# A change to a kernel

A Trainium2 kernel in raw Bass. Each change is traced through the code before it is run; then its result is given, and at the end why.

## The inputs

From the reference program:

~~~python
kernel_name = 'mk_xattn_ffn_d1_seqx_r4_38bf6c'
~~~

The reference program's inputs, by name, type and shape:

~~~text
x: float32 [4, 1024, 256]
ctx_1024: float32 [4, 154, 256]
L0_xattn_Wq: float32 [256, 256]
L0_xattn_Wk: float32 [256, 256]
L0_xattn_Wv: float32 [256, 256]
L0_xattn_Wp: float32 [256, 256]
L0_xattn_bp: float32 [256]
L0_xattn_ln_g: float32 [16]
L0_xattn_ln_b: float32 [16]
L0_ffn_W_gate_router: float32 [256, 8]
L0_ffn_expert_bias: float32 [8]
L0_ffn_Wg: float32 [8, 256, 192]
L0_ffn_Wu: float32 [8, 256, 192]
L0_ffn_Wd: float32 [8, 192, 256]
L0_ffn_Wg_s: float32 [256, 192]
L0_ffn_Wu_s: float32 [256, 192]
L0_ffn_Wd_s: float32 [192, 256]
~~~

## The kernel

This version passes the check below. Parts that the changes do not touch are left out, as marked.

~~~python
from contextlib import ExitStack
import concourse.bass as bass
from concourse import mybir
from concourse.bass import ds
import numpy as np
F32 = mybir.dt.float32
F16 = mybir.dt.float16
I32 = mybir.dt.int32
ALU = mybir.AluOpType
ACT = mybir.ActivationFunctionType
AX = mybir.AxisListType.X
P = 128
B, N, D = 4, 1024, 256
M, H, HD = 154, 16, 16
KC = D // P
GH = 4
G = H // GH
GW = GH * HD
KT = B + 1
R_ = M - P
CH = GH + 1
TT = 2
QH = 512
NB = B * N // QH
UNITS = NB * G
PIECES = B * N // (TT * P)
EARLY = 3
LATE = PIECES - 2
TILES = B * N // P
E, F = 8, 192
FC = 2
FP = F // FC
SLOTS = 2 * TILES + E
ROW = D + 4
SCALE = 8.0 / HD
EPS = 1e-5
GUARD = 64.0
NOWHERE = B * N
SPARE = (SLOTS - 2 * TILES) * P
QUADS = TILES // 4
PARTS = 4
PT = TILES // PARTS
PP = PIECES // PARTS
REGION = B * N + P
NOROW = E * REGION
ROWS = NOROW + SPARE
BIG = 1e30
BASE = 16
def quads(eng, tiles, body):
    body(0)
    with eng.Fori(1, tiles // 4 - 1) as a:
        body(a)
    body(tiles // 4 - 1)
def more(a, tiles):
    return not (isinstance(a, int) and a == tiles // 4 - 1)
def build(nc, x, xT, ctxT, wq, wkv, wp, bp, ln_g, ln_b, centre, ident, ident16, own, wr, wgu, wd, wgu_s, wd_s, e_bias, tri_c, rev_c, reg_c, tok_c, tst_c, fill_c,
          gate_c, x2_cols, sorted_rows, out):
    ctx = ExitStack()
    with ctx:
        def sb(name, shape, dt=F32):
            return ctx.enter_context(nc.sbuf_tensor(name, shape, dt))
        def ps(name, shape, dt=F32):
            return ctx.enter_context(nc.psum_tensor(name, shape, dt))
        def sem(name):
            return ctx.enter_context(nc.semaphore(name))
        def views(memory, *shapes):
            at, out_ = 0, []
            for shape in shapes:
                n_ = int(np.prod(shape))
                v_ = memory[:, at:at + n_]
                if len(shape) == 2:
                    v_ = v_.rearrange("p (a b) -> p a b", a=shape[0])
                if len(shape) == 3:
                    v_ = v_.rearrange("p (a b c) -> p a b c", a=shape[0], b=shape[1])
                out_.append(v_)
                at += n_
            return out_
# ... lines 78 to 89 left out
        XR = sb("XR", [P, TILES, ROW])
        LGT = sb("LGT", [P, PP // 2, P])
# ... lines 92 to 95 left out
        VS = sb("VS", [P, B, H, 2 * HD])
        VR = sb("VR", [P, B, G, GW])
        ON = sb("ON", [P, 2, 2 * HD])
        OR_ = sb("OR", [P, GH, HD])
# ... lines 100 to 103 left out
        OTT = sb("OTT", [P, 3, QH])
# ... lines 105 to 124 left out
        KT_ = scores_in[:, 0:k_words].bitcast(F16).rearrange("p (l g n) -> p l g n", l=2, g=G)
        KR = scores_in[:, k_words:].bitcast(F16).rearrange("p (l g b n) -> p l g b n", l=2, g=G, b=B)
# ... lines 127 to 133 left out
        wgu_sb, wd_sb = views(experts[:, :], (KC, E, 2 * F), (FC, E, D))
        (tri, ones, ebias, rev, region, tokens, ex, sc, sbias, cand, oh1, oh2, cum_a, cum_b, slot, small, carry, total, base, pos_f, pos, wts) = views(
            route[:, :], (P,), (P,), (E,), (E,), (E,), (TILES,), *[(PT, E)] * 9, (8, PT), (E,), (E,), (E,), (2, PT), (2, TILES), (2, PT))
        pos = pos.bitcast(I32)
# ... lines 138 to 152 left out
        bankQ = ps("bankQ", [P, 512])
        bankR = ps("bankR", [P, 512])
        kv_in = sem("kv_in")
        kx_in = sem("kx_in")
# ... lines 157 to 204 left out
        exp_done = sem("exp_done")
        pv_ready = sem("pv_ready")
        pv_norm = sem("pv_norm")
        d_log = sem("d_log")
# ... lines 209 to 213 left out
        o_done = sem("o_done")
# ... lines 215 to 217 left out
        lg_ready = sem("lg_ready")
# ... lines 219 to 221 left out
        placed = sem("placed")
        r_based = sem("r_based")
        spares = sem("spares")
        aside_n = {e_.engine: sem(f"aside{n_}") for n_, e_ in enumerate((nc.sync, nc.scalar, nc.vector, nc.gpsimd))}
# ... lines 226 to 231 left out
        r_tot = sem("r_tot")
        r_sum = sem("r_sum")
        routed = sem("routed")
        scat = [sem(f"scat{i}") for i in range(4)]
# ... lines 236 to 252 left out
        def gate_bank(k):
            return bankS[:, k % 2, :]
        def down_bank(k):
            return bankS[:, 2 + k % 2, 0:D]
        def row_bank(h):
            return (bankV[:, :], bankD[:, :])[h]
# ... lines 259 to 262 left out
        def aside(eng):
            eng.sem_inc(aside_n[eng.engine], 1)
        squares = lambda n: X2T[:, n, :] if n < 2 else nq[:, :, :, :, :].rearrange("p t g j d -> p (t g j d)")
        q_bank = lambda n: bankR[:, :] if n == 1 else bankQ[:, :]
        halves = [(hl, g) for hl in range(2) for g in range(G)]
        turn_bank = [bankS[:, 3, :], bankV[:, :], bankD[:, :]]
# ... lines 269 to 273 left out
        def _(sp):
# ... lines 275 to 289 left out
            for b, (t0, t1) in enumerate(((EARLY * TT, 16), (16, TILES))):
                sp.dma_start(X1[:, t0:t1, :], x_t[:, t0:t1]).then_inc(x_rows[b + 1], 16)
            for dst, src in ((tri, tri_c[0]), (ones, tri_c[1]), (ebias, e_bias.partition_broadcast(P)), (rev, rev_c), (region, reg_c), (carry, reg_c),
                             (tokens, tok_c)):
                sp.dma_start(dst, src).then_inc(r_in, 16)
# ... lines 295 to 297 left out
            def store(m):
                sp.wait_ge(x2t_sb, m + 1)
                sp.dma_start(x2_cols[m], X2T[:, m % 2, :]).then_inc(x2t_st[m % 2], 16)
# ... lines 301 to 309 left out
            def load_shared(a):
                if a == 2:
                    sp.wait_ge(s_gu, 1)
                if a >= 3:
                    sp.wait_ge(s_gu, 3 * a - 3)
                for h in range(2):
                    if a < QUADS - 1:
                        sp.wait_ge(x2t_st[h], 16 * (a + 1))
                    sp.dma_start(xs_of(a)[:, 2 * h:2 * h + 2], x2_cols[2 * a + h].rearrange("p (t c) -> p t c", t=2)).then_inc(s_ld[a % 2], 16)
            out_t = out[0:B * N].rearrange("(t p) d -> p t d", p=P)
            def set_out(a):
                sp.wait_ge(s_yd, 2 * a + 2)
                sp.dma_start(out_t[:, 4 * a:4 * a + 4], X1[:, 4 * a:4 * a + 4]).then_inc(out_set, 16)
            def spare_rows(e):
                at = sp.value_load(spare_at[0:1, e:e + 1], min_val=0, max_val=NOROW - P)
                sp.dma_start(sorted_rows.rearrange("s p r -> (s p) r")[ds(at, P), :], fill_c[0]).then_inc(spare_in, 16)
# ... lines 326 to 329 left out
            store(LATE - 2)
            sp.wait_ge(s_ready, 2 * UNITS)
            load_shared(1)
            sp.wait_ge(pv_ready, UNITS)
            for dst, src in ((tstart, tst_c), (gates_at, gate_c)):
                sp.dma_start(dst, src).then_inc(t_in, 16)
# ... lines 336 to 355 left out
            def load_rows(a):
                for h in range(2):
                    if not isinstance(a, int) or a >= 1:
                        sp.wait_ge(f_xt["e"], 2 * a + (h - 1))
                        sp.wait_ge(e_dst, 2 * a + (h - 1))
                    aside(sp)
                    for k in (2 * h, 2 * h + 1):
                        at = sp.value_load(rowt[0:1, ds(4 * a + k, 1)], min_val=0, max_val=ROWS // P - 1)
                        sp.dma_start(x_row[:, k], sorted_rows[ds(at, 1), :, :].rearrange("o p r -> p (o r)")).then_inc(f_ld["e"][h], 16)
# ... lines 365 to 368 left out
        def _(pool):
            for n in range(EARLY):
                pool.dma_start(early_x[n], xT.rearrange("(k p) t -> p k t", p=P)[:, :, 256 * n:256 * (n + 1)]).then_inc(x_early[n], 16)
            def load(n):
                pool.wait_ge(u_ready, 1 if n == EARLY + 1 else n - 1)
                pool.dma_start(x_in[:, n % 2, :, :], xT.rearrange("(k p) t -> p k t", p=P)[:, :, 256 * n:256 * (n + 1)]).then_inc(x_ld[n % 2], 16)
# ... lines 375 to 410 left out
            def biased(m):
                pool.wait_ge(qv_ready, m + 1)
                pool.tensor_tensor(X1[:, TT * m:TT * m + TT], X1[:, TT * m:TT * m + TT],
                                   bp_sb[:, :].unsqueeze(1).to_broadcast([P, TT, D]), ALU.add).then_inc(bias_done, 1)
            pool.wait_ge(kr_set, GH)
            for b in range(3):
                pool.wait_ge(x_rows[b], 16)
            pool.wait_ge(c_in, 16 * 4)
            for i in range(4):
                at = SPARE // 4 * i
                pool.dma_start(out[B * N + at:B * N + at + SPARE // 4].rearrange("(a p) d -> a p d", p=P), fill_c[2 * i:2 * i + 2, :, 0:D]).then_inc(y_st[i], 16)
            n_scat = [0]
            def scatter(rows, index):
                pool.indirect_dma_start(sorted_rows.rearrange("s p r -> (s p) r"), bass.IndirectOffsetOnAxis(ap=index, axis=0), rows, None,
                                        bounds_check=ROWS - 1, oob_is_err=False).then_inc(scat[n_scat[0] % 4], 16)
                n_scat[0] += 1
            def landed():
                for s in scat:
                    pool.wait_ge(s, 16 * (n_scat[0] // 4))
            def scattered(c, j):
                t, k = PT * c + j // 2, j % 2
                scatter(XR[:, t, :], pos[:, k, t:t + 1])
            for m in range(PIECES):
                biased(m)
                n = m + EARLY + 1
                if m >= 1 and n < PIECES:
                    load(n)
                if m >= PIECES - 5 and m < PIECES - 1:
                    pool.wait_ge(placed, 1)
                    pool.wait_ge(x2_ready, PP)
                    for j in range(4 * (m - PIECES + 5), 4 * (m - PIECES + 6)):
                        pool.wait_ge(pv_ready, UNITS // 2 + 2 + j // 2)
                        scattered(0, j)
            pool.wait_ge(placed, 2)
            pool.wait_ge(x2_ready, 2 * PP)
            for j in range(2 * PT):
                pool.wait_ge(pv_ready, min(UNITS, UNITS - 4 + j // 3))
                scattered(1, j)
            pool.wait_ge(placed, 3)
            pool.wait_ge(x2_ready, 3 * PP)
            for j in range(2 * PT):
                if j % 4 == 0:
                    landed()
                scattered(2, j)
            pool.wait_ge(placed, 4)
            pool.wait_ge(x2_ready, LATE)
            pool.wait_ge(l_x2, len(late))
            for j in range(2 * PT):
                if j % 4 == 0:
                    landed()
                scattered(3, j)
            pool.wait_ge(out_set, 16 * QUADS)
            for k in range(4):
                pool.wait_ge(y_st[k], BASE)
            pool.wait_ge(routed, 1)
            for i in range(SLOTS):
                pool.wait_ge(f_yd["e"], i + 1)
                if i >= 3:
                    pool.wait_ge(y_st[(i - 3) % 4], BASE + 16 * ((i - 3) // 4 + 1))
                for k in range(min(i, 2)):
# ... lines 471 to 473 left out
                pool.indirect_dma_start(out, bass.IndirectOffsetOnAxis(ap=dest[:, i:i + 1], axis=0), y_out[:, i % 4], None,
                                        bounds_check=B * N + SPARE - 1, oob_is_err=True, compute_op=ALU.add).then_inc(y_st[i % 4], 16)
        @block.scalar
        def _(act):
            act.preload_act_table_set("natural_log_exp_and_others")
            def square(n):
                act.wait_ge(u_ready, n + 1)
                if n >= 2:
                    act.wait_ge(qs_ready, n)
                act.activation(squares(n), q_bank(n), ACT.Square).then_inc(sq_ready, 1)
            def root(n):
                act.wait_ge(qv_ready, n + 1)
                if n >= 2:
                    act.wait_ge(qs_ready, n - 1)
                act.activation(qln[:, n % 2], qss[:, n % 2], ACT.Ln).then_inc(act_q, 1)
                act.wait_ge(act_q, n + 1)
                act.activation(qr[:, n % 2], qln[:, n % 2], ACT.Exp, scale=-0.5).then_inc(qr_ready, 1)
            def high(n):
                act.wait_ge(nq_ready, n + 1)
                if n >= 1:
                    act.wait_ge(qt_ready, n)
                act.activation(qs[:, :, :, :, 0, :].rearrange("p t g j d -> p (t g j) d"),
                               nq[:, :, :, :, :].rearrange("p t g j d -> p (t g j) d"), ACT.Copy).then_inc(q_hi, 1)
            def columns_out(n):
                act.wait_ge(qt_ready, n + 1)
                act.activation(qT[:, (n // 2) % 3, :, 256 * (n % 2):256 * (n % 2) + 256],
                               q_bank(n).bitcast(F16).rearrange("p (g t) -> p g t", g=G), ACT.Copy).then_inc(q_done, 1)
            def turned(i):
                hl, g = halves[i]
                act.wait_ge(kt_rd, i + 1)
                act.activation(KT_[:, hl, g, :], turn_bank[i % 3].bitcast(F16)[:, 0:KT * P], ACT.Copy).then_inc(kt_act, 1)
            def value_rows(b2):
                act.wait_ge(v_rd, b2 + 1)
                act.wait_ge(v_zero, 1)
                src = value_bank[b2 % 3].rearrange("p (b h a d) -> p b h a d", b=2, a=2, d=HD)
                dst = VS[:, 2 * b2:2 * b2 + 2].rearrange("p b (h a) d -> p b h a d", a=2)
                for a_ in range(2):
                    act.activation(dst[:, :, :, a_, a_ * HD:(a_ + 1) * HD], src[:, :, :, a_, :], ACT.Copy).then_inc(v_rows, 1)
# ... lines 512 to 545 left out
            def exps(u, chunks):
                n, g = divmod(u, G)
                b = n // 2
                if u == 0 and 0 in chunks:
                    act.wait_ge(guarded, 2)
                if u >= 2 and 0 in chunks:
                    act.wait_ge(pv_ready, u - 1)
                for c in chunks:
                    act.wait_ge(s_ready, 2 * u + (1 if c < GH else 2))
                    act.activation(Pb[:, u % 2, c, :], bankS[:, c % GH, :], ACT.Exp,
                                   bias=bias[:, b, GH * g + c:GH * g + c + 1] if c < GH else biasR[:, b, g:g + 1]).then_inc(exp_done, 1)
            def denominators(u):
                act.wait_ge(pv_ready, u + 2)
                if u >= 2:
                    act.wait_ge(pv_norm, u)
                act.activation(rec[:, 0], bankD[:, :], ACT.Ln).then_inc(d_log, 1)
                act.wait_ge(d_log, u // 2 + 1)
                act.activation(rec[:, 0], rec[:, 0], ACT.Exp, scale=-1.0).then_inc(d_rec, 1)
            def out_root(m):
                act.wait_ge(ov_ready, m + 1)
                act.activation(oln[:, :], omv[:, :, 1], ACT.Ln).then_inc(act_o, 1)
                act.wait_ge(act_o, m + 1)
                act.activation(orr[:, :], oln[:, :], ACT.Exp, scale=-0.5).then_inc(or_ready, 1)
            def out_columns(m):
                act.wait_ge(x2t_ready, m + 1)
                if m >= 2:
                    act.wait_ge(x2t_st[m % 2], 16 * (m // 2))
                act.activation(X2T[:, m % 2, :], bankR[:, :], ACT.Copy).then_inc(x2t_sb, 1)
            def logit_exps(c):
                if c >= 1:
                    act.wait_ge(r_tot, c)
                act.wait_ge(lt_ready, c + 1)
                rows = (bankR if c < PARTS - 1 else bankD)[:, 0:PT * 32].rearrange("p (t e) -> p t e", e=32)
                act.activation(ex, rows[:, :, 0:E], ACT.Exp, scale=-1.0).then_inc(r_exp, 1)
            for n in range(NB):
                for g in range(G):
                    u, pc = G * n + g, q_piece(n, g)
                    if g % 2 == 0:
# ... lines 584 to 591 left out
                        if m >= 0:
                            out_columns(m)
                        c, step = divmod(m, PP)
                        if c >= 1 and step == 0:
                            logit_exps(c - 1)
                        if pc < PIECES:
# ... lines 598 to 609 left out
            def shared_first(a):
                act.wait_ge(s_gu, 3 * a + 1)
                if a >= 1:
                    act.wait_ge(s_h, 2 * a - 1)
                act.activation(gs0, bankS[:, 0, :], ACT.Silu).then_inc(s_si, 1)
            def shared_second(a):
                act.wait_ge(s_gu, 3 * a + 3)
                if a >= 1:
                    act.wait_ge(s_h, 2 * a)
                act.activation(gs1[0:P // 2], bankS[0:P // 2, 2, :], ACT.Silu).then_inc(s_si, 1)
            def shared(a):
                shared_first(a)
                shared_second(a)
            out_root(LATE - 1)
            denominators(UNITS - 2)
            shared_first(0)
            out_columns(LATE - 1)
# ... lines 627 to 632 left out
            def columns(a):
                for h in range(2):
                    act.wait_ge(f_xt["e"], 2 * a + (h + 1))
                    act.activation(x_col[:, 2 * h:2 * h + 2], row_bank(h).rearrange("p (t c) -> p t c", t=2), ACT.Copy) \
                        .then_inc(f_xc["e"], 1)
            def ffn(kind, tiles):
                def gates(a):
                    for k in range(4):
                        act.wait_ge(f_gu[kind], 4 * a + (k + 1))
                        if not isinstance(a, int) or a >= 1:
                            act.wait_ge(f_h[kind], 4 * a + (k - 3))
                        act.activation(act_g[:, k], gate_bank(k)[:, 0:F], ACT.Silu).then_inc(f_si[kind], 1)
                    if more(a, tiles):
                        columns(a + 1)
                return gates
# ... lines 648 to 659 left out
        def _(pe):
            def times_two(bank, width, columns, weights):
                for t in range(TT):
                    for k in range(KC):
                        last = pe.matmul(bank[:, t * width:(t + 1) * width], columns(t, k), weights[:, k, :], start=(k == 0), stop=(k == KC - 1))
                return last
            def turn_two(bank, rows):
                for t in range(TT):
                    for k in range(KC):
                        last = pe.transpose(bank[:, (t * KC + k) * P:(t * KC + k + 1) * P], rows[:, t, k * P:(k + 1) * P], id32[:, :])
                return last
            def values(b2):
                if b2 >= 3:
                    pe.wait_ge(v_rows, 2)
                for b in range(2):
                    for k in range(KC):
                        at = (2 * b2 + b + (1 if b2 >= 2 else 0)) * P
                        last = pe.matmul(value_bank[b2 % 3][:, b * D:(b + 1) * D], c_x[:, k, at:at + P],
                                         wkv_sb[:, k, D:2 * D], start=(k == 0), stop=(k == KC - 1))
                last.then_inc(v_rd, 1)
            def turned_keys(i):
                hl, g = halves[i]
                pe.wait_ge(k_hl, 2 * hl + 2)
                if i >= 3:
                    pe.wait_ge((kt_dve, kt_act)[(i - 3) % 2], (i - 3) // 2 + 1)
                for t in range(KT):
                    last = pe.transpose(turn_bank[i % 3].bitcast(F16)[:, t * P:(t + 1) * P],
                                        khl[:, hl, t, GH * g:GH * g + GH].rearrange("p h a d -> p (h a d)"), id16[:, :])
                last.then_inc(kt_rd, 1)
            def project(n):
                if n < EARLY:
                    pe.wait_ge(x_early[n], 16)
                    xs = early_x[n]
                else:
                    pe.wait_ge(x_ld[n % 2], 16 * ((n - EARLY) // 2 + 1))
                    xs = x_in[:, n % 2]
                if n >= 2:
                    pe.wait_ge(q_done, n if n >= EARLY else 1)
                times_two(q_bank(n), D, lambda t, k: xs[:, k, t * P:(t + 1) * P], wq_sb).then_inc(u_ready, 1)
            def turned_queries(n):
                pe.wait_ge(qs_ready, n + 1)
                for g in range(G):
                    for t in range(TT):
                        last = pe.transpose(q_bank(n).bitcast(F16)[:, g * 256 + t * P:g * 256 + (t + 1) * P],
                                            qs[:, t, g].rearrange("p j a d -> p (j a d)"), id16[:, :])
                last.then_inc(qt_ready, 1)
# ... lines 706 to 755 left out
            def rest_scores(u):
                n, g = divmod(u, G)
                b = n // 2
                q = qT[:, n % 3, g, :]
                if u == 0:
                    pe.wait_ge(kr_set, GH)
                pe.wait_ge(exp_done, CH * u + 1)
                for hl in range(2):
                    last = pe.matmul(bankS[:, 0, :], KR[:, hl, g, b, :], q, start=(hl == 0), stop=(hl == 1))
                last.then_inc(s_ready, 1)
            def weighted(u):
# ... lines 767 to 776 left out
                    for c, (v_at, d_at) in enumerate(at):
                        pe.matmul(bankD[d_at:d_at + 32, :], ON[:, a_, :], Pb[:, u % 2, 2 * c + a_, :], start=(a_ == 0), stop=False)
                for c, (v_at, d_at) in enumerate(at):
                    pe.matmul(bankV[v_at:v_at + 32, :], VR[:, b, g, 32 * c:32 * c + 32], Pb[:, u % 2, GH, :], start=False, stop=True)
                for c, (v_at, d_at) in enumerate(at):
                    last = pe.matmul(bankD[d_at:d_at + 32, :], ones_r[:, 32 * c:32 * c + 32], Pb[:, u % 2, GH, :], start=False, stop=True)
                last.then_inc(pv_ready, 1)
            def out_project(m, bank):
                n = m // 2
                pe.wait_ge(pv_norm, G * n + G)
                return times_two(bank, D, lambda t, k: OTT[:, (2 * n + k) % 3, 256 * (m % 2) + t * P:256 * (m % 2) + (t + 1) * P], wp_sb)
            def logits(bank):
                for k in range(KC):
                    for j in range(2 * TT):
                        last = pe.matmul(bank[32 * j:32 * j + 32, 0:P], wr_sb[:, k, :], X2T[:, j // TT, ((j % TT) * KC + k) * P:((j % TT) * KC + k + 1) * P],
                                         start=(k == 0), stop=(k == KC - 1))
                return last
            def logit_rows(bank):
                for i in range(PP // 2):
                    last = pe.transpose(bank[:, i * P:(i + 1) * P], LGT[:, i, :], id32[:, :])
                last.then_inc(lt_ready, 1)
            def turned_out(m):
                pe.wait_ge(x2_ready, m + 1)
                turn_two(bankR, XR[:, TT * m:TT * m + TT]).then_inc(x2t_ready, 1)
            def counts(c, bank):
                if c == 0:
                    pe.wait_ge(r_in, 16 * 7)
                pe.wait_ge(r_tot, c + 1)
                pe.matmul(bank[:, TT * E:TT * E + E], tri, total, start=True, stop=True)
                pe.matmul(bank[:, TT * E + E:TT * E + 2 * E], ones, total, start=True, stop=True).then_inc(r_sum, 1)
            def routed_out(m):
                pe.wait_ge(x2t_sb, m + 1)
                c, step = divmod(m, PP)
                if m % 2 == 1:
                    logits(bankR).then_inc(lg_ready, 1)
                elif c >= 1 and step == 0:
                    pe.wait_ge(o_done, 2 * c)
                    logit_rows(bankR)
                elif c >= 1:
                    counts(c - 1, bankR)
            for n in range(NB):
                for g in range(G):
                    u, pc = G * n + g, q_piece(n, g)
                    scores(u)
                    if u >= 1:
                        weighted(u - 1)
                    rest_scores(u)
                    if g % 2 == 0:
                        m = 2 * n - 3 + g // 2
                        if m >= 0:
                            turned_out(m)
                        if pc < PIECES:
                            project(pc)
                        if m >= 0:
                            routed_out(m)
                    else:
                        m = 2 * n - 2 + g // 2
                        if m >= 0:
                            c, step = divmod(m - 1, PP)
                            if m % 2 == 0:
                                pe.wait_ge(o_done, m // 2)
                            else:
                                pe.wait_ge(x2t_sb, m)
                                if c >= 1 and step == 0:
                                    pe.wait_ge(r_exp, c)
                                if c >= 1 and step == 2:
                                    pe.wait_ge(r_based, c)
                            out_project(m, bankR).then_inc(y_ready, 1)
                        if pc < PIECES:
                            turned_queries(pc)
            def shared_up(a, c):
                if c == 0:
                    pe.wait_ge(s_ld[a % 2], 32 * (a // 2) + 32)
                if a >= 1:
                    if c == 0:
                        pe.wait_ge(s_si, 2 * a - 1)
                    else:
                        pe.wait_ge(s_h, 2 * a - 2 + c)
                for k in range(KC):
                    last = pe.matmul(bankS[:, c, :], wgus_sb[:, k, c * P:(c + 1) * P], xs_of(a)[:, :, k * P:(k + 1) * P],
                                     start=(k == 0), stop=(k == KC - 1))
                last.then_inc(s_gu, 1)
            def shared_down(a):
                pe.wait_ge(s_h, 2 * a + 2)
                if a >= 1:
                    pe.wait_ge(s_yd, 2 * a)
                banks = (bankS[:, 3, :], bankQ[:, :])
                half = P // 2
                for t in range(2):
                    for r, bank in enumerate(banks):
                        pe.matmul(bank[:, t * D:(t + 1) * D], hs0[:, a % 2, 2 * r + t], wds_sb[:, 0, :], start=True, stop=False)
                    for r, bank in enumerate(banks):
                        rows = slice(half * r, half * r + half)
                        last = pe.matmul(bank[:, t * D:(t + 1) * D], hs1[rows, a % 2, t], wds_sb[rows, 1, :], start=False, stop=True)
                last.then_inc(s_y, 1)
            weighted(UNITS - 1)
            pe.wait_ge(ws_in, 16 * 2)
            shared_up(0, 0)
# ... lines 875 to 891 left out
            pe.wait_ge(o_done, LATE // 2)
            counts(2, bankR)
            def expert(tile):
                return pe.value_load(etile[0:1, ds(tile, 1)], min_val=0, max_val=E - 1)
            def transposes(a, h):
                pe.wait_ge(f_ld["e"][h], 32 * a + 32)
                for t in range(2):
                    for k in range(KC):
                        last = pe.transpose(row_bank(h)[:, (t * KC + k) * P:(t * KC + k + 1) * P], x_row[:, 2 * h + t, k * P:(k + 1) * P], id32[:, :])
                last.then_inc(f_xt["e"], 1)
            def ffn(kind, tiles):
                def four(a):
                    def up(k, e_):
                        if k % 2 == 0:
                            pe.wait_ge(f_xc["e"], 2 * a + (k // 2 + 1))
                        for c in range(KC):
                            rhs = wgu_sb[:, c, ds(e_, 1), :].rearrange("p o f -> p (o f)")
                            last = pe.matmul(gate_bank(k)[:, 0:2 * F], x_col[:, k, c * P:(c + 1) * P], rhs, start=(c == 0), stop=(c == KC - 1))
                        last.then_inc(f_gu[kind], 1)
                    def turn(k):
                        pe.wait_ge(f_h[kind], 4 * a + (k + 1))
                        for c in range(FC):
                            last = pe.transpose((bankQ, bankR)[k % 2][0:FP, c * P:(c + 1) * P], h_in[:, k % 2, c * FP:(c + 1) * FP], id32[:, :])
                        last.then_inc(f_ht[kind], 1)
                    def down(k, e_):
                        pe.wait_ge(f_hc[kind], 4 * a + (k + 1))
                        if k >= 2 or not isinstance(a, int) or a >= 1:
                            pe.wait_ge(f_yd[kind], 4 * a + (k - 1))
                        for c in range(FC):
                            rhs = wd_sb[0:FP, c, ds(e_, 1), :].rearrange("p o d -> p (o d)")
                            last = pe.matmul(down_bank(k), h_col[0:FP, k, c * P:(c + 1) * P], rhs,
                                             start=(c == 0), stop=(c == FC - 1))
                        last.then_inc(f_y[kind], 1)
# ... lines 925 to 941 left out
            def shared(a):
                shared_up(a, 0)
                shared_up(a, 1)
                if a == PARTS - 1:
                    counts(PARTS - 1, late_bank[0])
                shared_down(a - 1)
                shared_up(a, 2)
# ... lines 949 to 957 left out
        def _(dve):
            link_n = [0]
            def link(ins):
                link_n[0] += 1
                ins.then_inc(pre, 1)
                dve.wait_ge(pre, link_n[0])
# ... lines 964 to 987 left out
            def stats(t0, tiles):
                for t in range(tiles):
                    last = dve.bn_stats(xstat[:, t, :], X1[:, t0 + t, :])
                link(last)
                for t in range(tiles):
                    last = dve.bn_aggr(xmv[:, t, :], xstat[:, t, :])
                link(last)
                link(dve.tensor_scalar(qeps[:, 0:tiles], xmv[:, 0:tiles, 1], EPS, EPS, ALU.add, ALU.mult))
            def spreads(n, at):
                dve.wait_ge(sq_ready, n + 1)
                if n >= 2:
                    dve.wait_ge(qr_ready, n - 1)
                link(dve.tensor_reduce(qss[:, n % 2], squares(n).rearrange("p (h d) -> p h d", d=HD), AX, ALU.add))
                for t in range(TT):
                    last = dve.tensor_scalar(qss[:, n % 2, t * H:(t + 1) * H], qss[:, n % 2, t * H:(t + 1) * H], 1.0 / HD,
                                             qeps[:, at + t:at + t + 1], ALU.mult, ALU.add)
                last.then_inc(qv_ready, 1)
            def queries(n):
                dve.wait_ge(qr_ready, n + 1)
                if n >= 1:
                    dve.wait_ge(qs_ready, n)
                nq_h = nq[:, :, :, :, :].rearrange("p t g j d -> p (t g j) d")
                dve.tensor_tensor(nq_h, q_bank(n).rearrange("p (h d) -> p h d", d=HD),
                                  qr[:, n % 2].unsqueeze(2).to_broadcast([P, TT * H, HD]), ALU.mult).then_inc(nq_ready, 1)
                hi, lo = (qs[:, :, :, :, l, :].rearrange("p t g j d -> p (t g j) d") for l in range(2))
                dve.wait_ge(q_hi, n + 1)
                dve.tensor_tensor(lo, nq_h, hi, ALU.subtract).then_inc(qs_ready, 1)
            def turned(i):
                hl, g = halves[i]
                dve.wait_ge(kt_rd, i + 1)
                dve.tensor_copy(KT_[:, hl, g, :], turn_bank[i % 3].bitcast(F16)[:, 0:KT * P]).then_inc(kt_dve, 1)
            def value_rest(b2):
                dve.wait_ge(v_rd, b2 + 3)
                for b in range(2):
                    dve.tensor_tensor(VR[:, 2 * b2 + b].rearrange("p g (j d) -> p g j d", d=HD),
                                      value_bank[(b2 + 2) % 3][:, b * D:(b + 1) * D].rearrange("p (g j d) -> p g j d", g=G, d=HD),
                                      own_sb[:, :].unsqueeze(1).unsqueeze(3).to_broadcast([P, G, GH, HD]), ALU.mult).then_inc(v_rest, 1)
# ... lines 1025 to 1068 left out
            def norm(u):
                n, g = divmod(u, G)
                if u // 2 >= 3:
                    dve.wait_ge(y_ready, 2 * ((u // 2 - 3) // 2) + 2)
                dve.wait_ge(pv_ready, u + 2)
                dve.wait_ge(d_rec, u // 2 + 1)
                link(dve.tensor_tensor(rec[:, 1], bankD[:, :], rec[:, 0], ALU.mult))
                link(dve.scalar_tensor_tensor(out=rec[:, 1], in0=rec[:, 1], scalar=-2.0, in1=rec[:, 0], op0=ALU.add, op1=ALU.mult))
                for at in (0, GW):
                    dve.scalar_tensor_tensor(out=OTT[at:at + GW, (u // 2) % 3, :], in0=bankV[at:at + GW, :], scalar=-1.0,
                                             in1=rec[GW - at:2 * GW - at, 1], op0=ALU.mult, op1=ALU.mult).then_inc(pv_norm, 1)
            def added(m):
                dve.wait_ge(y_ready, m + 1)
                dve.wait_ge(bias_done, m + 1)
                xr = X1[:, TT * m:TT * m + TT]
                link(dve.tensor_tensor(xr, xr, bankR[:, :].rearrange("p (t d) -> p t d", t=TT), ALU.add))
                for t in range(TT):
                    last = dve.bn_stats(ostat[:, t, :], X1[:, TT * m + t])
                link(last)
                for t in range(TT):
                    last = dve.bn_aggr(omv[:, t, :], ostat[:, t, :])
                link(last)
                dve.tensor_scalar(omv[:, :, 1], omv[:, :, 1], EPS, None, ALU.add).then_inc(ov_ready, 1)
            def out_rows(m):
                dve.wait_ge(or_ready, m + 1)
                if m == 0:
                    dve.wait_ge(v_rows, 4)
                for t in range(TT):
                    last = dve.tensor_scalar(XR[:, TT * m + t, 0:D], X1[:, TT * m + t], omv[:, t, 0:1], orr[:, t:t + 1], ALU.subtract, ALU.mult)
                last.then_inc(x2_ready, 1)
            def out_logits(m):
                dve.wait_ge(lg_ready, m // 2 + 1)
                dve.tensor_copy(LGT[:, (m // 2) % 2, :], bankR[:, 0:P]).then_inc(o_done, 1)
            tile_of = lambda a: a.unsqueeze(2).to_broadcast([P, PT, E])
            of_e = lambda a: a.unsqueeze(1).to_broadcast([P, PT, E])
            def scored(c):
                if c == 0:
                    dve.wait_ge(r_in, 16 * 7)
                dve.wait_ge(r_exp, c + 1)
                link(dve.tensor_scalar(ex, ex, 1.0, None, ALU.add))
                link(dve.reciprocal(sc, ex))
                link(dve.tensor_tensor(sbias, sc, of_e(ebias), ALU.add))
            def best(k):
                link(dve.tensor_reduce(small[:, 1], sbias, AX, ALU.max))
                link(dve.tensor_tensor(cand, sbias, tile_of(small[:, 1]), ALU.is_equal))
                link(dve.tensor_tensor(cand, cand, of_e(rev), ALU.mult))
                link(dve.tensor_reduce(small[:, 2 + k], cand, AX, ALU.max))
            def taken(k):
                oh = (oh1, oh2)[k]
                link(dve.tensor_tensor(oh, cand, tile_of(small[:, 2 + k]), ALU.is_equal))
                link(dve.tensor_tensor(cand, oh, sc, ALU.mult))
                link(dve.tensor_reduce(small[:, 4 + k], cand, AX, ALU.add))
                if k == 0:
                    link(dve.scalar_tensor_tensor(out=sbias, in0=oh, scalar=-BIG, in1=sbias, op0=ALU.mult, op1=ALU.add))
            def counted(c):
                link(dve.tensor_tensor(cum_a, oh1, oh2, ALU.add))
                a_, b_ = cum_a, cum_b
                for step_ in (1, 2, 4):
                    dve.tensor_copy(b_[:, 0:step_], a_[:, 0:step_])
                    link(dve.tensor_tensor(b_[:, step_:], a_[:, step_:], a_[:, 0:PT - step_], ALU.add))
                    a_, b_ = b_, a_
                if c >= 1:
                    dve.wait_ge(r_sum, c)
                dve.tensor_copy(total, a_[:, PT - 1, :]).then_inc(r_tot, 1)
            def weights():
                link(dve.tensor_tensor(slot, cum_b, oh1, ALU.subtract))
                link(dve.tensor_tensor(slot, slot, oh2, ALU.subtract))
                link(dve.tensor_tensor(small[:, 6], small[:, 4], small[:, 5], ALU.add))
                link(dve.tensor_scalar(small[:, 6], small[:, 6], 1e-20, None, ALU.add))
                link(dve.reciprocal(small[:, 7], small[:, 6]))
                link(dve.tensor_tensor(wts, small[:, 4:6], small[:, 7].unsqueeze(1).to_broadcast([P, 2, PT]), ALU.mult))
            def sums_of(c, bank):
                dve.wait_ge(r_sum, c + 1)
                link(dve.tensor_tensor(base, carry, bank[:, TT * E:TT * E + E], ALU.add))
                dve.tensor_tensor(carry, carry, bank[:, TT * E + E:TT * E + 2 * E], ALU.add).then_inc(r_based, 1)
            def places_of(c):
                dve.wait_ge(r_based, c + 1)
                link(dve.tensor_tensor(slot, slot, of_e(base), ALU.add))
                for k, oh in enumerate((oh1, oh2)):
                    link(dve.tensor_tensor(cand, slot, oh, ALU.mult))
                    link(dve.tensor_reduce(pos_f[:, k], cand, AX, ALU.add))
                link(dve.tensor_copy(pos[:, :, PT * c:PT * c + PT], pos_f))
                link(dve.tensor_copy(XR[:, PT * c:PT * c + PT, D], tokens[:, PT * c:PT * c + PT]))
                link(dve.tensor_copy(XR[:, PT * c:PT * c + PT, D + 2:D + 4].rearrange("p t k -> p k t"), wts))
                dve.tensor_scalar(XR[:, PT * c:PT * c + PT, D + 1], small[:, 2], -1.0, float(E), ALU.mult, ALU.add).then_inc(placed, 1)
            for n in range(NB):
                for g in range(G):
                    u, pc = G * n + g, q_piece(n, g)
                    if g % 2 == 0:
                        m = 2 * n - 3 + g // 2
                        if pc < PIECES:
                            stats(TT * pc, TT)
                        if m >= 0:
                            out_rows(m)
                        if u >= 2:
                            norm(u - 2)
                        if pc < PIECES:
                            spreads(pc, 0)
                        if m >= 0 and m % 2 == 1:
                            out_logits(m)
                        c, step = divmod(m - PP, PP)
                        if c >= 0 and step == 1:
                            taken(0)
                            best(1)
                        if c >= 0 and step == 2:
                            sums_of(c, bankR)
                            weights()
                    else:
                        m = 2 * n - 2 + g // 2
                        if pc < PIECES:
                            queries(pc)
                        if m >= 0:
                            added(m)
                        c, step = divmod(u // 2 - 7, PP)
                        if c >= 0 and step == 0:
                            scored(c)
                            best(0)
                        if c >= 0 and step == 1:
                            taken(1)
                            counted(c)
                        if c >= 0 and step == 2:
                            places_of(c)
            def moments(k, m):
                dve.wait_ge(l_y, k + 1)
                dve.wait_ge(bias_done, m + 1)
                xr = X1[:, TT * m:TT * m + TT]
                link(dve.tensor_tensor(xr, xr, late_bank[k].rearrange("p (t d) -> p t d", t=TT), ALU.add))
                for t in range(TT):
                    last = dve.bn_stats(ostat[:, t, :], X1[:, TT * m + t])
                link(last)
                for t in range(TT):
                    last = dve.bn_aggr(late_mv[:, k, t, :], ostat[:, t, :])
                link(last)
                dve.tensor_scalar(late_mv[:, k, :, 1], late_mv[:, k, :, 1], EPS, None, ALU.add).then_inc(l_ov, 1)
            def rows_of(k, m):
                dve.wait_ge(l_or, k + 1)
                for t in range(TT):
                    last = dve.tensor_scalar(XR[:, TT * m + t, 0:D], X1[:, TT * m + t], late_mv[:, k, t, 0:1], late_r[:, k, t:t + 1],
                                             ALU.subtract, ALU.mult)
                last.then_inc(l_x2, 1)
            def spare_rows():
                dve.wait_ge(t_in, 16 * 2)
                link(dve.tensor_tensor(count[:, 0], carry, region, ALU.subtract))
                n_i = count[:, 1].bitcast(I32)
                link(dve.tensor_scalar(n_i, count[:, 0], float(P - 1), None, ALU.add))
                link(dve.tensor_scalar(n_i, n_i, 7, 7, ALU.arith_shift_right, ALU.logical_shift_left))
                link(dve.tensor_copy(padded, n_i))
                dve.tensor_copy(spare_at, carry).then_inc(spares, 1)
            def tile_tables():
                a_, b_ = padded, sums[:, 0]
# ... lines 1219 to 1250 left out
            def ffn(kind, tiles):
                def four(a):
                    def inner(k):
                        dve.wait_ge(f_si[kind], 4 * a + (k + 1))
                        if k >= 2 or not isinstance(a, int) or a >= 1:
                            dve.wait_ge(f_ht[kind], 4 * a + (k - 1))
                        dve.tensor_tensor(h_in[:, k % 2], act_g[:, k], gate_bank(k)[:, F:2 * F], ALU.mult).then_inc(f_h[kind], 1)
                    def columns(k):
                        dve.wait_ge(f_ht[kind], 4 * a + (k + 1))
                        aside(dve)
                        dve.tensor_copy(h_col[0:FP, k], (bankQ, bankR)[k % 2][0:FP, 0:D]).then_inc(f_hc[kind], 1)
                    def result(k):
                        dve.wait_ge(f_y[kind], 4 * a + (k + 1))
                        if not isinstance(a, int) or a >= 1:
                            dve.wait_ge(y_st[k], BASE + 16 * a)
                        dve.wait_ge(e_dst, 2 * a + (k // 2 + 1))
                        aside(dve)
                        w_k = w_slot[:, ds(4 * a + k, 1)]
                        dve.tensor_tensor(y_out[:, k], down_bank(k), w_k.to_broadcast([P, D]), ALU.mult).then_inc(f_yd[kind], 1)
# ... lines 1270 to 1278 left out
                    columns(3)
                    result(2)
                    if more(a, tiles):
                        places(a + 1)
                    result(3)
                return four
            def shared_result(a):
                dve.wait_ge(s_y, a + 1)
                for r, bank in enumerate((bankS[:, 3, :], bankQ[:, :])):
                    xt = X1[:, 4 * a + 2 * r:4 * a + 2 * r + 2]
                    dve.tensor_tensor(xt, xt, bank.rearrange("p (t d) -> p t d", t=2), ALU.add).then_inc(s_yd, 1)
            def shared_first(a):
                dve.wait_ge(s_gu, 3 * a + 2)
                dve.wait_ge(s_si, 2 * a + 1)
                if a >= 2:
                    dve.wait_ge(s_y, a - 1)
                dve.tensor_tensor(hs0[:, a % 2], gs0, bankS[:, 1, :].rearrange("p (t c) -> p t c", t=4), ALU.mult).then_inc(s_h, 1)
            def shared_second(a):
                half = P // 2
                dve.wait_ge(s_gu, 3 * a + 3)
                dve.wait_ge(s_si, 2 * a + 2)
                for r in range(2):
                    last = dve.tensor_tensor(hs1[half * r:half * r + half, a % 2], gs1[0:half, 2 * r:2 * r + 2],
                                             bankS[half:P, 2, 2 * P * r:2 * P * r + 2 * P].rearrange("p (t c) -> p t c", t=2), ALU.mult)
                last.then_inc(s_h, 1)
            out_rows(LATE - 1)
            norm(UNITS - 2)
            shared_first(0)
            taken(0)
            moments(0, LATE)
            moments(1, LATE + 1)
            rows_of(0, LATE)
            rows_of(1, LATE + 1)
            out_logits(LATE - 1)
            best(1)
            shared_second(0)
            dve.wait_ge(l_lg, 1)
            dve.tensor_copy(LGT[:, 1, :], late_bank[0][:, 0:P]).then_inc(l_done, 1)
            taken(1)
            counted(2)
            shared_first(1)
            shared_result(0)
            shared_second(1)
            sums_of(2, bankR)
            weights()
            places_of(2)
            scored(PARTS - 1)
            best(0)
            shared_first(2)
            taken(0)
            best(1)
            shared_result(1)
            shared_second(2)
            taken(1)
            counted(PARTS - 1)
            weights()
            shared_first(3)
            sums_of(PARTS - 1, late_bank[0])
            places_of(PARTS - 1)
            spare_rows()
            shared_result(2)
# ... lines 1340 to 1348 left out
_OUT = (B, N, D)
def kernel(**inputs):
# ... lines 1351 to 1359 left out
    a["ctxT"] = np.ascontiguousarray(np.concatenate([c[:, :, :P].reshape(D, B * P), rest.reshape(D, P), np.tile(rest, (1, 1, GH)).reshape(D, B * P)], axis=1))
# ... lines 1361 to 1379 left out
    row = np.arange(P)
    a["tri_c"] = np.stack([row[:, None] < row[None, :], np.ones((P, P), bool)]).astype(np.float32)
    a["rev_c"] = np.tile(np.arange(E, 0, -1, dtype=np.float32), (P, 1))
    a["reg_c"] = np.tile(np.arange(E, dtype=np.float32) * REGION, (P, 1))
    a["tok_c"] = (np.arange(TILES)[None, :] * P + row[:, None]).astype(np.float32)
    a["tst_c"] = np.tile(np.arange(SLOTS, dtype=np.float32) * P, (P, 1))
# ... lines 1386 to 1388 left out
    a["gate_c"] = np.tile(np.stack([BASE + 16 * ((i - 1) // 4), BASE + 16 * ((i - 2) // 4)]).astype(np.float32), (P, 1, 1))
    nc = _bacc.Bacc("TRN2", target_bir_lowering=False, num_devices=1)
    args = {n: nc.dram_tensor(f"in_{n}", v.shape, mybir.dt.from_np(v.dtype), kind="ExternalInput").ap() for n, v in a.items()}
    out = nc.dram_tensor("out", (B * N + SPARE, D), F32, kind="ExternalOutput").ap()
    scratch = {n: nc.dram_tensor(n, shape, F32, kind="Internal").ap() for n, shape in (
# ... lines 1394 to 1398 left out
~~~

## The check

Each version is built for the chip and then run in the instruction-level simulator with its race detector on. The run must end, and the outputs must be finite and agree with the reference within bounds. A version can fail by a data race, a semaphore race, a deadlock, NaN or inf, wrong values, a read of memory that it has not written, or a refusal by the build. The simulator fills memory that was never written with NaN and refuses most reads of bytes that still belong to an earlier tile.

## Change 1, to the kernel above

~~~diff
--- before.py
+++ after.py
@@ -439,7 +439,7 @@
                     pool.wait_ge(placed, 1)
                     pool.wait_ge(x2_ready, PP)
                     for j in range(4 * (m - PIECES + 5), 4 * (m - PIECES + 6)):
-                        pool.wait_ge(pv_ready, UNITS // 2 + 2 + j // 2)
+                        pool.wait_ge(pv_ready, UNITS - 10 + j // 2)
                         scattered(0, j)
             pool.wait_ge(placed, 2)
             pool.wait_ge(x2_ready, 2 * PP)
@@ -802,18 +802,18 @@
                 if c == 0:
                     pe.wait_ge(r_in, 16 * 7)
                 pe.wait_ge(r_tot, c + 1)
-                pe.matmul(bank[:, TT * E:TT * E + E], tri, total, start=True, stop=True)
-                pe.matmul(bank[:, TT * E + E:TT * E + 2 * E], ones, total, start=True, stop=True).then_inc(r_sum, 1)
+                pe.matmul(bank[:, TT * D - 2 * E:TT * D - E], tri, total, start=True, stop=True)
+                pe.matmul(bank[:, TT * D - E:TT * D], ones, total, start=True, stop=True).then_inc(r_sum, 1)
             def routed_out(m):
                 pe.wait_ge(x2t_sb, m + 1)
                 c, step = divmod(m, PP)
                 if m % 2 == 1:
+                    if c >= 1 and step == 3:
+                        counts(c - 1, bankR)
                     logits(bankR).then_inc(lg_ready, 1)
                 elif c >= 1 and step == 0:
                     pe.wait_ge(o_done, 2 * c)
                     logit_rows(bankR)
-                elif c >= 1:
-                    counts(c - 1, bankR)
             for n in range(NB):
                 for g in range(G):
                     u, pc = G * n + g, q_piece(n, g)
@@ -835,12 +835,12 @@
                             c, step = divmod(m - 1, PP)
                             if m % 2 == 0:
                                 pe.wait_ge(o_done, m // 2)
+                                if c >= 1 and step == 3:
+                                    pe.wait_ge(r_based, c)
                             else:
                                 pe.wait_ge(x2t_sb, m)
                                 if c >= 1 and step == 0:
                                     pe.wait_ge(r_exp, c)
-                                if c >= 1 and step == 2:
-                                    pe.wait_ge(r_based, c)
                             out_project(m, bankR).then_inc(y_ready, 1)
                         if pc < PIECES:
                             turned_queries(pc)
@@ -1139,8 +1139,8 @@
                 link(dve.tensor_tensor(wts, small[:, 4:6], small[:, 7].unsqueeze(1).to_broadcast([P, 2, PT]), ALU.mult))
             def sums_of(c, bank):
                 dve.wait_ge(r_sum, c + 1)
-                link(dve.tensor_tensor(base, carry, bank[:, TT * E:TT * E + E], ALU.add))
-                dve.tensor_tensor(carry, carry, bank[:, TT * E + E:TT * E + 2 * E], ALU.add).then_inc(r_based, 1)
+                link(dve.tensor_tensor(base, carry, bank[:, TT * D - 2 * E:TT * D - E], ALU.add))
+                dve.tensor_tensor(carry, carry, bank[:, TT * D - E:TT * D], ALU.add).then_inc(r_based, 1)
             def places_of(c):
                 dve.wait_ge(r_based, c + 1)
                 link(dve.tensor_tensor(slot, slot, of_e(base), ALU.add))
@@ -1168,9 +1168,10 @@
                             out_logits(m)
                         c, step = divmod(m - PP, PP)
                         if c >= 0 and step == 1:
-                            taken(0)
+                            best(0)
+                        if c >= 0 and step == 2:
                             best(1)
-                        if c >= 0 and step == 2:
+                        if c >= 0 and step == 3:
                             sums_of(c, bankR)
                             weights()
                     else:
@@ -1180,14 +1181,15 @@
                         if m >= 0:
                             added(m)
                         c, step = divmod(u // 2 - 7, PP)
+                        if c >= 1 and step == 0:
+                            places_of(c - 1)
                         if c >= 0 and step == 0:
                             scored(c)
-                            best(0)
                         if c >= 0 and step == 1:
+                            taken(0)
+                        if c >= 0 and step == 2:
                             taken(1)
                             counted(c)
-                        if c >= 0 and step == 2:
-                            places_of(c)
             def moments(k, m):
                 dve.wait_ge(l_y, k + 1)
                 dve.wait_ge(bias_done, m + 1)
@@ -1304,6 +1306,7 @@
             out_rows(LATE - 1)
             norm(UNITS - 2)
             shared_first(0)
+            best(0)
             taken(0)
             moments(0, LATE)
             moments(1, LATE + 1)
~~~

### Trace

1. Hunks in order.
 - Pool: the `pv_ready` threshold before `scattered(0, j)` goes from 18 + j//2 to 22 + j//2 (UNITS = 32).
 - `counts`: outputs move from columns 16:24 and 24:32 to 496:504 and 504:512 (TT*D = 512, E = 8).
 - `routed_out`: `counts(c - 1, bankR)` moves from even m, step 2, to odd m, step 3, before `logits`.
 - PE odd slots: the `r_based` wait moves from odd m to even m, with m-1 at step 3.
 - `sums_of`: reads the new columns.
 - DVE even slots: step 1 `best(0)`, step 2 `best(1)`, step 3 `sums_of` and `weights`.
 - DVE odd slots: step 0 `places_of(c - 1)` then `scored(c)`; step 1 `taken(0)`; step 2 `taken(1)` and `counted`.
 - DVE tail: `best(0)` is added before `taken(0)`.

2. Slot numbers. NB = 8, G = 4, PP = 4, LATE = 14. In even slots m = u/2 - 3; in odd slots PE has m = 2n-2+g//2, so u=19 gives 7, u=21 gives 8, u=31 gives 13. The bankR sequence on PE is out_project(7) at u=19, turned_out(7) and routed_out(7) at u=20, out_project(8) at u=21.

3. Do `counts` calls keep their number? Odd m with step 3 and c>=1: m=7 gives counts(0) at u=20, m=11 gives counts(1) at u=28; m=3 has c=0. The largest m of the loop's even slots is 12, which takes the `logit_rows` branch. The tail has counts(2, bankR) and counts(3, late_bank[0]). Four calls, so `r_sum` still reaches 4 in order.

4. Is the DVE pipeline complete for each part?
 - Part 0: scored at u=15, best(0) u=16 (m=5), taken(0) u=17, best(1) u=18, taken(1) and counted u=19, sums_of and weights u=20 (m=7), places_of(0) at u=23.
 - Part 1: scored u=23, best(0) u=24, taken(0) u=25, best(1) u=26, taken(1) and counted u=27, sums_of and weights u=28, places_of(1) u=31.
 - Part 2: scored u=31; the tail then has best(0), taken(0), best(1), taken(1), counted(2). u=30 has m=12, step 0, hence nothing.
 Every stage occurs once and in dependency order; the added tail `best(0)` replaces the one removed at u=31.

5. Could the delayed places_of(0) read buffers already reused? It reads `slot`, `base`, `oh1`, `oh2`, `wts`, `small[:, 2]` and uses `cand`. Between u=20 and u=23 no routing call runs. Within u=23 it precedes scored(1), which writes only ex, sc and sbias. `best(0)` of part 1 (small[:, 2], cand) is at u=24, taken(0) (oh1) at u=25, weights(1) at u=28. At u=31 places_of(1) likewise precedes the tail's best(0). Most of these steps are `link`ed, scored's among them, which stand between places_of's last step and the next best(0), and places_of waits `r_based` >= c+1, which also fences the unlinked `carry` write. Intact.

6. Between best(0) and taken(0), now in different slots, is `cand` disturbed? Only places_of, best and taken write it, and none intervenes (u=16 to 17). Similarly best(1) at u=18 to taken(1) at u=19.

7. Now logits(7) follows counts(0) into the same bank. Does it destroy the counts? logits writes columns 0:128 of quadrants j; the counts sit at 496:512. The Trainium skill states that a matmul opening a group clears the written bits over its 2 KiB bank and quadrants but leaves the data. Both count groups are single start-and-stop matmuls, so no later accumulation needs those bits. The numbers survive. The old columns 16:32 would have been overwritten, so the move matters.

8. Can DVE read the counts while PE is writing logits(7)? `r_sum` rises before logits, and the Trainium skill describes a collision for two engines in one bank and quadrant even at disjoint columns. At u=20 DVE first runs `out_logits(7)`, which waits `lg_ready` >= 4; logits at m=1,3,5,7 make that the increment of logits(7), its last matmul. `sums_of(0)` comes later on DVE's queue. At u=28, lg_ready >= 6 does the same for m=11. That line closes it.

9. The next bankR writer. At u=21, m=8: `pe.wait_ge(o_done, m // 2)` gives 4, and divmod(7,4) = (1,3), so `r_based` >= 1, raised by the second read of sums_of(0). At u=29, m=12: divmod(11,4) = (2,3), `r_based` >= 2. The removed wait guarded m=7 and m=11, before which there is no longer a counts. turned_queries goes to bankQ except piece 1, long past. ACT's out_columns(7) read ended before `x2t_sb` 8, awaited by routed_out ahead of counts.

10. Is there a cycle? counts(0) at PE u=20 waits `r_tot` >= 1 from DVE u=19, which needs y_ready 8 from PE u=19. DVE u=20 needs x2t-independent inputs first: out_rows(7) from ACT's or_ready, norm(18) wanting pv_ready 20 (weighted(19), early in PE u=20), then lg_ready and r_sum. PE u=21 needs r_based 1 from DVE u=20. Each edge points to an earlier slot or to earlier work in the same slot.

11. `ex` reuse: logit_exps(1) on ACT at m=8 (u=22) waits r_tot 1, raised at u=19, after scored(0). For m=12 (u=30), r_tot 2 is from u=27. out_project(9) at u=23 waits r_exp 2, and DVE's u=23 follows with no need of later work.

12. Pool: can the later `placed` stall it fatally? At m=11 it issues biased(11) and load(15) before `placed` >= 1, raised at DVE u=23. Thresholds 22,22,23,23 then free biased(12); DVE needs bias_done 13 only at u=29. After 25 comes biased(13), needed at u=31; after 27 and 29 biased(14) and biased(15), needed only by the tail's moments. pv_ready 29 is PE u=29, whose printed needs stop at bias_done 12. `placed` >= 2 is awaited after all biases, and arrives at u=31. No circle; `weighted` and `scores` are partly left out and nothing is guessed about them.

13. Scatter safety: part 0's rows need x2_ready 4 and placed 1, still the last step of places_of; pos and XR slices are per part. Thresholds only delay.

14. Tail columns: counts(2, bankR) and sums_of(2, bankR) agree on 496:512. late_bank[0] is rearranged to two tiles of 256, so it has 512 columns and 504:512 is inside. The lines between are partly unseen; no printed write to those columns falls between writer and reader.

15. Weighing: no fault found. The riskiest access is sums_of reading bankR beside logits(7); `dve.wait_ge(lg_ready, m // 2 + 1)` ahead of it and `pe.wait_ge(r_based, c)` behind it should close it. The version is expected to pass.

Verdict before the run: it passes the check (chance of passing: 88 in 100).

### Result

The version passed the check. It also gave the right result on a Trainium2 chip.

## Why change 1 passed

A near version failed with a data race:

~~~text
PsumBankConflict: PSUM bank conflict (core 0): DVE READ(bankR) and the earlier PE WRITE(bankR) both use PSUM bank 7, partitions 0-31, and nothing orders them: the earlier instruction is PE instruction #780 and engine DVE is only synchronized with PE instructions through #778.
Prior Instruction I-4718 :  PE Matmult out=[dt.float32@bankR_set+504:[[512, 128], [1, 8]]] in=[dt.float32@route_set+960:[[1072, 128], [1, 8]], dt.float32@route_set+128:[[1072, 128], [1, 128]]] start_tensor_calc=True stop_tensor_calc=True tile_size=(128, 128) tile_position=(0, 0)  update:S[r_sum]++1
[cut]
~~~

From that version to this one:

~~~diff
--- before.py
+++ after.py
@@ -809,7 +809,7 @@
                 c, step = divmod(m, PP)
                 if m % 2 == 1:
-                    logits(bankR).then_inc(lg_ready, 1)
                     if c >= 1 and step == 3:
                         counts(c - 1, bankR)
+                    logits(bankR).then_inc(lg_ready, 1)
                 elif c >= 1 and step == 0:
                     pe.wait_ge(o_done, 2 * c)
~~~

In this version `counts(c - 1, bankR)` is issued before `logits(bankR).then_inc(lg_ready, 1)`. The easiest place to break is `out_logits`, which waits only on `lg_ready` and then reads `bankR[:, 0:P]`. The Trainium skill says matmuls complete in program order, so `lg_ready`, raised by the last logits matmul, also covers both count matmuls. The counts outlive logits because they now lie in columns 496:512, while logits writes 0:128 and its start clears written bits, not data. `sums_of` follows on DVE's queue, and `pe.wait_ge(r_based, c)` holds back the next `out_project`.

The near version issued logits first. `lg_ready` could then release DVE while the counts were still to come. Its message names a PE write at `bankR_set+504` that updates `r_sum`: the `ones` matmul of `counts`, PE #780, with DVE synchronized only through #778. The #778 is likely the last logits matmul. The DVE instruction is cut off; it is likely the `out_logits` copy, since `sums_of` waits on `r_sum`.

The deciding rule, from the skill and enforced by the message, is that two engines may not touch one bank and quadrant together, even at disjoint columns. The near version on a chip: not run.

The trace in hindsight. The forecast was right. Step 8 decided it: the `lg_ready` increment rides on logits' last matmul, after the counts, so DVE enters bankR with PE finished there. Step 7 supplied the other half, that the counts survive logits. 

Step 8 examined `sums_of` against logits. The near version's pair is likely the reverse, the `out_logits` read against `counts`; the same increment closes both, but that pair was not named.

Step 14 rested on left-out lines for `late_bank[0]`, and step 12 left `weighted` and `scores` open; step 11 leaned on ACT loop lines partly left out. The passing run settles those for the checker, and the chip run gave the right result.

To carry over. When a second group of matmuls joins a PSUM bank that another engine reads after a semaphore, check that the increment it waits on rides on the last matmul issued into that bank or on a later one, or that the matmuls issued behind it wait for the read, even if the columns are disjoint.
